# A change to a kernel

A Trainium2 kernel in Tile for eight cores. Each change is traced through the code before it is run; then its result is given, and at the end why.

## The reference

~~~python
import numpy as np
import jax
import jax.numpy as jnp
def _softmax(x, axis=-1):
    return jax.nn.softmax(x, axis=axis)
def _gelu(x):
    return jax.nn.gelu(x, approximate=True)
def _silu(x):
    return jax.nn.silu(x)
def _sigmoid(x):
    return jax.nn.sigmoid(x)
def _layernorm(x, axis=-1, eps=1e-05):
    m = jnp.mean(x, axis=axis, keepdims=True)
    v = jnp.var(x, axis=axis, keepdims=True)
    return (x - m) / jnp.sqrt(v + eps)
def _scatter_add(tgt, idx, src, axis=0):
    return tgt.at[idx].add(src)
def _segment_sum(src, seg, n):
    return jax.ops.segment_sum(src, seg, n)
kernel_name = 'mk_prb_d1_jaxref_r8_150ec5'
def setup_float32(seed: int=0):
    np.random.seed(seed)
    _w = jnp.asarray
    def _L0_attn_setup():
        import jax, jax.numpy as jnp
        import numpy as np
        B, S, D, H = (2, 128, 128, 16)
        DK = D // H
        DE = D // 8
        SCALE = 1.0 / float(np.sqrt(DK))
        def _reference_tuple_inner(X, Wq, Wk, Wv, Wo, We):
            b, s, d = X.shape
            h, dk = (H, d // H)
            ctx = X @ We.T
            influence = jnp.einsum('bqe,bke->bqk', ctx, ctx)
            def heads(W):
                return (X @ W.T).reshape(b, s, h, dk).transpose(0, 2, 1, 3)
            Q, K, V = (heads(Wq), heads(Wk), heads(Wv))
            scores = jnp.einsum('bhqd,bhkd->bhqk', Q, K) * SCALE + 0.1 * influence[:, None]
            attn = jax.nn.softmax(scores, axis=-1)
            out = jnp.einsum('bhqk,bhkd->bhqd', attn, V)
            out = out.transpose(0, 2, 1, 3).reshape(b, s, d) @ Wo.T
            return (out, attn)
        key = jax.random.key(0)
        ks = jax.random.split(key, 6)
        p = lambda k, shape: jax.random.normal(k, shape, dtype=jnp.float32) * 0.02
        return {'X': jax.random.normal(ks[0], (B, S, D), dtype=jnp.float32), 'Wq': p(ks[1], (D, D)), 'Wk': p(ks[2], (D, D)), 'Wv': p(ks[3], (D, D)), 'Wo': p(ks[4], (D, D)), 'We': p(ks[5], (DE, D))}
    _L0_attn_in = _L0_attn_setup()
    def _L0_ffn_setup():
        import jax, jax.numpy as jnp
        import numpy as np
        NUM_EXPERTS = 8
        TOP_K = 2
        key = jax.random.key(0)
        ks = jax.random.split(key, 6)
        B, S, D, F = (2, 256, 128, 512)
        E = NUM_EXPERTS
        sd = 1.0 / np.sqrt(D)
        sf = 1.0 / np.sqrt(F)
        return {'x': jax.random.normal(ks[0], (B, S, D), dtype=jnp.float32), 'gate_w': jax.random.normal(ks[1], (E, D), dtype=jnp.float32) * sd, 'w1': jax.random.uniform(ks[2], (F, E, D), dtype=jnp.float32, minval=-sd, maxval=sd), 'b1': jax.random.uniform(ks[3], (E, F), dtype=jnp.float32, minval=-sd, maxval=sd), 'w2': jax.random.uniform(ks[4], (D, E, F), dtype=jnp.float32, minval=-sf, maxval=sf), 'b2': jax.random.uniform(ks[5], (E, D), dtype=jnp.float32, minval=-sf, maxval=sf)}
    _L0_ffn_in = _L0_ffn_setup()
    _d = {'L0_attn_X': _L0_attn_in['X'], 'L0_attn_Wq': _L0_attn_in['Wq'], 'L0_attn_Wk': _L0_attn_in['Wk'], 'L0_attn_Wv': _L0_attn_in['Wv'], 'L0_attn_Wo': _L0_attn_in['Wo'], 'L0_attn_We': _L0_attn_in['We'], 'L0_ffn_gate_w': _L0_ffn_in['gate_w'], 'L0_ffn_w1': _L0_ffn_in['w1'], 'L0_ffn_b1': _L0_ffn_in['b1'], 'L0_ffn_w2': _L0_ffn_in['w2'], 'L0_ffn_b2': _L0_ffn_in['b2']}
    _x0 = _d['L0_attn_X']
    _d['L0_attn_X'] = jax.random.normal(jax.random.fold_in(jax.random.key(0), 1), (32, 256, 128), dtype=_x0.dtype)
    del _x0
    return _d
def reference_float32(L0_attn_X, L0_attn_Wq, L0_attn_Wk, L0_attn_Wv, L0_attn_Wo, L0_attn_We, L0_ffn_gate_w, L0_ffn_w1, L0_ffn_b1, L0_ffn_w2, L0_ffn_b2):
    def _L0_attn_ref(X, Wq, Wk, Wv, Wo, We):
        import jax, jax.numpy as jnp
        import numpy as np
        B, S, D, H = (2, 128, 128, 16)
        DK = D // H
        DE = D // 8
        SCALE = 1.0 / float(np.sqrt(DK))
        def _reference_tuple_inner(X, Wq, Wk, Wv, Wo, We):
            b, s, d = X.shape
            h, dk = (H, d // H)
            ctx = X @ We.T
            influence = jnp.einsum('bqe,bke->bqk', ctx, ctx)
            def heads(W):
                return (X @ W.T).reshape(b, s, h, dk).transpose(0, 2, 1, 3)
            Q, K, V = (heads(Wq), heads(Wk), heads(Wv))
            scores = jnp.einsum('bhqd,bhkd->bhqk', Q, K) * SCALE + 0.1 * influence[:, None]
            attn = jax.nn.softmax(scores, axis=-1)
            out = jnp.einsum('bhqk,bhkd->bhqd', attn, V)
            out = out.transpose(0, 2, 1, 3).reshape(b, s, d) @ Wo.T
            return (out, attn)
        return _reference_tuple_inner(X, Wq, Wk, Wv, Wo, We)[0]
    def _L0_ffn_ref(x, gate_w, w1, b1, w2, b2):
        import jax, jax.numpy as jnp
        import numpy as np
        NUM_EXPERTS = 8
        TOP_K = 2
        logits = jnp.einsum('bsd,ed->bse', x, gate_w)
        probs = jax.nn.softmax(logits, axis=-1)
        topk_probs, topk_idx = jax.lax.top_k(probs, TOP_K)
        oh = jax.nn.one_hot(topk_idx, NUM_EXPERTS, dtype=x.dtype)
        h = jnp.einsum('bsd,fed,bske->bskf', x, w1, oh)
        h = h + jnp.take(b1, topk_idx, axis=0)
        h = jax.nn.gelu(h)
        y = jnp.einsum('bskf,def,bske->bskd', h, w2, oh)
        y = y + jnp.take(b2, topk_idx, axis=0)
        out = jnp.sum(y * topk_probs[..., None], axis=-2)
        return out
    x = L0_attn_X
    xn = _layernorm(x, axis=-1)
    x = x + _L0_attn_ref(xn, L0_attn_Wq, L0_attn_Wk, L0_attn_Wv, L0_attn_Wo, L0_attn_We) + _L0_ffn_ref(xn, L0_ffn_gate_w, L0_ffn_w1, L0_ffn_b1, L0_ffn_w2, L0_ffn_b2)
    return x
_drawn_inputs = setup_float32
def setup_float32(seed=0):
    import zlib
    import numpy as np
    out = dict(_drawn_inputs(seed))
    spreads = {}
    factors = {'L0_attn_Wq': 8.0,
     'L0_attn_Wk': 8.0,
     'L0_attn_Wv': 8.0,
     'L0_attn_Wo': 8.0,
     'L0_attn_We': 8.0,
     'L0_ffn_b1': 6.983,
     'L0_ffn_b2': 4.924}
    for name, (base, spread) in spreads.items():
        noise = np.random.default_rng([zlib.crc32(name.encode()), seed]).standard_normal(out[name].shape)
        drawn = base * np.exp(spread * noise) if base else spread * noise
        out[name] = jnp.asarray(drawn.astype(out[name].dtype))
    for name, factor in factors.items():
        out[name] = (out[name] * factor).astype(out[name].dtype)
    return out
def setup_inputs():
    return {k: jnp.asarray(v).astype(jnp.bfloat16) for k, v in setup_float32(0).items()}
def reference(**inputs):
    out = reference_float32(**{k: v.astype(jnp.float32) for k, v in inputs.items()})
    return jax.tree.map(lambda v: v.astype(jnp.bfloat16), out)
~~~

## The kernel

This version passes the check below. Parts that the changes do not touch are left out, as marked.

~~~python
import concourse.bass as bass
import concourse.tile as tile
from concourse import mybir
from concourse.libnrt import ArmIdentity
from concourse.kernels.custom_comms.operand import get_peer_info
BF = mybir.dt.bfloat16
F32 = mybir.dt.float32
U32 = mybir.dt.uint32
ALU = mybir.AluOpType
ACT = mybir.ActivationFunctionType
AX = mybir.AxisListType
ENG = mybir.EngineType
NB, S, D, H, DK, DE = 4, 256, 128, 16, 8, 16
NT = NB * S // 128
E, F = 8, 512
SCALE = 1.0 / (DK ** 0.5)
HT = NT // 2
CAP = 192
NSC = CAP * E // 128
# ... lines 20 to 28 stand in the diff
            "L0_ffn_w2": (None, ax, None), "L0_ffn_b1": (ax, None)}
def kernel(tc, ins, outs):
    nc = tc.nc
    out = outs[0]
    X = ins["L0_attn_X"]
    phys = {ArmIdentity(i, n=128).logical: ArmIdentity(i, n=128).pa for i in range(128)}
    with (
        tc.sbuf_pool(name="const", bufs=1) as cp,
        tc.sbuf_pool(name="work", bufs=3) as wp,
        tc.sbuf_pool(name="probs", bufs=6) as pp,
        tc.tile_pool(name="dram", bufs=1, space=bass.MemoryType.DRAM) as dp,
        tc.psum_pool(name="ps_s", bufs=3) as ps_s,
        tc.psum_pool(name="ps_m", bufs=1) as ps_m,
# ... lines 42 to 48 stand in the diff
        def pair_of_banks():
            t = ps_s.tile([128, 2, 512], F32, name="hd", tag="sp")
            return t[:, 0, :], t[:, 1, :]
        with tc.collective(replica_groups=[list(range(8))], shared_outs=[wall[:], every[:]], sems=3) as cc:
          with tc.manual_schedule(engines={ENG.Activation, ENG.PE}):
            x_sb = cp.tile([128, NT, D], BF, name="x_sb")
# ... lines 55 to 61 left out
            b2n = cp.tile([E, D], BF, name="b2n")
# ... lines 63 to 77 left out
            nc.scalar.activation(out=warm[:], in_=epsb[:], func=ACT.Sqrt)
            aq = cp.tile([128, H, 32], BF, name="aq")
# ... lines 80 to 91 stand in the diff
            nc.gpsimd.memset(ident[:], 1.0)
            nc.gpsimd.affine_select(out=ident[:], in_=ident[:], pattern=[[-1, 128]], compare_op=ALU.is_equal,
                                    fill=0.0, base=0, channel_multiplier=1)
# ... lines 95 to 99 left out
            nc.gpsimd.affine_select(out=su[:], in_=ones[:], pattern=[[1, 128]], compare_op=ALU.is_gt,
                                    fill=0.0, base=0, channel_multiplier=-1)
            ce = cp.tile([128, 2, E], F32, name="ce")
            ce4 = ce[:].rearrange("p r (i j) -> p r i j", j=2)
# ... lines 104 to 111 stand in the diff
            hd = [pair_of_banks() for _ in range(3)]
            tw = scratch(BF)
            nc.tensor.transpose(tw[:, 0:128], wnat[:, 1, :], ident[:])
            nc.tensor.transpose(tw[:, 256:280], wegn[:], ident[0:24, 0:24])
            nc.tensor.transpose(tw[:, 128:256], wnat[:, 0, :], ident[:])
            web = tw[:, 256:256 + DE].unsqueeze(1).to_broadcast([128, H, DE])
# ... lines 118 to 124 stand in the diff
                    nc.vector.bn_stats(out=st[:, t, :], in_=x_sb[:, t, :])
            def emit_ag(t0, t1):
                for t in range(t0, t1):
                    nc.vector.bn_aggr(out=mv[:, t, :], in_=st[:, t, :])
                sl = slice(t0, t1)
                nc.scalar.activation(out=rstd[:, sl], in_=mv[:, sl, 1], func=ACT.Sqrt, bias=epsb[:])
            def emit_norm(t0, t1):
# ... lines 132 to 143 stand in the diff
                b, g = divmod(n, 4)
                rhs = xnT[:, 2 * b:2 * b + 2, :].rearrange("p t q -> p (t q)")
                qp = scratch().rearrange("p (i q) -> p i q", i=2)
                kp = qp[:, 0, :] if kbank is None else kbank[:, 0:S]
# ... lines 148 to 157 left out
            def emit_s(n):
                sps = [ps_s.tile([128, 2, 2, S], F32, name="sp") for _ in range(2)]
                for kt in range(2):
                    for j in range(4):
                        nc.tensor.matmul(sps[j // 2][:, j % 2, kt, :], lhsT=qk[32 * j:32 * j + 32, n, 0, kt * 128:kt * 128 + 128],
                                         rhs=qk[32 * j:32 * j + 32, n, 1, :], start=True, stop=True)
                for jp in range(2):
                    pt = pp.tile([128, 2, 2, S], BF, name="pt")
                    pts[2 * n + jp] = (pt, sps[jp])
            def emit_exp(u):
                pt, sp = pts[u]
                nc.scalar.activation(out=pt[:], in_=sp[:], func=ACT.Exp, scale=SCALE)
            rc = cp.tile([128, NB, 2, H], F32, name="rc")
            on = cp.tile([128, NB, 2, H, DK], BF, name="on")
            def emit_av(u):
                n, jp = divmod(u, 2)
                b, g = divmod(n, 4)
                pt, _ = pts.pop(u)
                for jj in range(2):
                    h = 4 * g + jp * 2 + jj
                    for qt in range(2):
                        for kt in range(2):
                            nc.tensor.matmul(av_bank[:, qt, h, :], lhsT=pt[:, jj, kt, qt * 128:qt * 128 + 128],
                                             rhs=vaug[:, 2 * b + kt, h, :], start=(kt == 0), stop=(kt == 1))
                if u % 8 == 7:
                    emit_on(b)
            def emit_on(b):
# ... lines 185 to 203 stand in the diff
                    nc.tensor.matmul(vp[:, i, :, :], lhsT=xnT[:, 4 * hf + i, :], rhs=wvT[:], start=True, stop=True)
                nc.vector.tensor_copy(out=vaug[:, 4 * hf:4 * hf + 4, :, 0:DK], in_=vp)
            head = tc.manual_schedule(engines={ENG.DVE})
# ... lines 207 to 223 left out
            emit_s(0)
            emit_norm(2, 8)
            ev = emit_qk(1, act=True)
            emit_xt(2, 4, hd[2][0])()
            emit_xt(4, 8, hd[2][1])()
# ... lines 229 to 235 stand in the diff
            lg = cp.tile([128, NT, E], F32, name="lg")
            nc.vector.tensor_copy(out=lg[:], in_=lg_ps)
            w1d = cp.tile([128, 4, D], BF, name="w1d")
            nc.gpsimd.tensor_tensor(out=w1d[:], in0=w1n[:], in1=w1n[:, :, D - 1:D].to_broadcast([128, 4, D]), op=ALU.subtract)
            def emit_expert_weights():
# ... lines 241 to 247 left out
                cc.remote_dma_broadcast_einops(wall[:], mine[:], remote_sem=cc.sems[0], repeat="R p f -> S p R f")
                cc.wait_inc(cc.sems[0], 16, acquire=[wall[:]])
# ... lines 250 to 272 left out
            nc.vector.tensor_tensor(out=oh[:].rearrange("p k t e -> p (k t) e"),
                                    in0=iota8[:].unsqueeze(1).to_broadcast([128, 2 * NT, E]),
                                    in1=mif[:].rearrange("p k t -> p (k t)").unsqueeze(2).to_broadcast([128, 2 * NT, E]), op=ALU.is_equal)
            ms = cp.tile([128, 2, HT, E], BF, name="ms")
            nc.vector.tensor_tensor(out=ms[:].rearrange("p h t e -> p (h t) e"), in0=oh[:, 0, :, :], in1=oh[:, 1, :, :], op=ALU.add)
            emit_v(0)
# ... lines 279 to 285 stand in the diff
                bc = [128, NT, E]
                nc.vector.scalar_tensor_tensor(out=q[:], in0=r[:], scalar=float(NSC), in1=ce[:, 0:1, :].to_broadcast(bc), op0=ALU.mult, op1=ALU.add)
                nc.vector.scalar_tensor_tensor(out=q1[:], in0=r[:], scalar=128.0, in1=ce[:, 1:2, :].to_broadcast(bc), op0=ALU.is_ge, op1=ALU.mult)
                nc.vector.tensor_scalar(out=q2[:], in0=r[:], scalar1=float(CAP), scalar2=float(FAR), op0=ALU.is_ge, op1=ALU.mult)
                nc.vector.tensor_tensor(out=q[:], in0=q[:], in1=q1[:], op=ALU.add)
                nc.vector.tensor_tensor(out=q[:], in0=q[:], in1=q2[:], op=ALU.add)
                for k in range(2):
# ... lines 293 to 301 stand in the diff
                        for p in scs:
                            tc.declare_no_dep(i.ins, p.ins, reason="slots of different assignments are different rows")
                        scs.append(i)
                nc.sync.dma_start(out=xt[:].rearrange("p s d -> p (s d)"), in_=dst[:, :].rearrange("(p s) d -> p (s d)", p=128))
            def emit_route():
                pf = av_flat[:, 0:NT * E].rearrange("p (h t e) -> p h t e", h=2, e=E)
                nc.tensor.matmul(pf, lhsT=su[:], rhs=ms[:], start=True, stop=False)
                for tt in range(HT - 1):
                    n = HT - 1 - tt
                    nc.tensor.matmul(pf[:, :, tt + 1:HT, :], lhsT=ones[:], rhs=ms[:, :, tt:tt + 1, :].to_broadcast([128, 2, n, E]),
                                     start=False, stop=(tt == HT - 2))
# ... lines 313 to 326 stand in the diff
                                        in1=sm[:].unsqueeze(1).to_broadcast([128, 2, NT]), op=ALU.mult)
# ... lines 328 to 334 stand in the diff
                    nc.tensor.transpose(gt[0:E, t * 128:t * 128 + 128], gateb[:, t, :], ident[:])
# ... lines 336 to 362 stand in the diff
                                         start=(c == 0), stop=(c == 3))
                for c in range(4):
                    for j in range(2):
# ... lines 366 to 406 stand in the diff
                nc.vector.scalar_tensor_tensor(out=ok[:, 0:na], in0=rcf, scalar=1.0 / DEN[0], in1=ok[:, 0:na], op0=ALU.is_le, op1=ALU.mult)
                nc.vector.tensor_scalar(out=ok[:, na:NOK], in0=idx[:].rearrange("p k t -> p (k t)"), scalar1=float(FAR), scalar2=None, op0=ALU.is_lt)
                nc.vector.tensor_reduce(out=cnt[:], in_=ok[:], axis=AX.X, op=ALU.add)
                nc.vector.tensor_copy(out=cntb[:], in_=cnt[:])
# ... lines 411 to 497 stand in the diff
                if n and n % 4 == 0:
                    held.append(2 * n)
                else:
# ... lines 501 to 541 stand in the diff
~~~

## The check

Each version is built for the chip and then run in the instruction-level simulator with its race detector on. The run must end, and the outputs must be finite and agree with the reference within bounds. A version can fail by a data race, a semaphore race, a deadlock, NaN or inf, wrong values, a read of memory that it has not written, or a refusal by the build. The simulator fills memory that was never written with NaN and refuses most reads of bytes that still belong to an earlier tile. Tile gives a tile its slot at its first write; tiles of one tag take their slots in the order in which the code first writes them, while other ready work may be reordered; a deadlock over slots is found when the kernel is built.

## Change 1, to the kernel above

~~~diff
--- before.py
+++ after.py
@@ -20,9 +20,9 @@
 EW = 2 * F
 FAR = 1 << 20
 PASSES = 3
+ROW = D + 2 + 2 * E
 DEN = (1e-25, 1e30)
 NG = 16
-PRE = 10
 def input_shard_spec():
     ax = ("core_a", "core_b", "hbm")
     return {"L0_attn_X": (ax, None, None), "L0_ffn_w1": (None, ax, None),
@@ -42,7 +42,8 @@
     ):
         wall = cp.tile([128, E, EW], BF, name="wall")
         every = cp.tile([128, 8, NB, 2 * D], BF, name="every")
-        av_bank = ps_m.tile([128, 2, H, DK + 1], F32, name="av_bank")
+        av_full = ps_m.tile([128, 512], F32, name="av_full")
+        av_bank = av_full[:, 0:2 * H * (DK + 1)].rearrange("p (q h r) -> p q h r", q=2, h=H)
         misc = ps_m.tile([128, 512], F32, name="misc")
         def scratch(dt=F32):
             return misc[:] if dt == F32 else misc[:].bitcast(BF)
@@ -80,12 +81,11 @@
             ak = cp.tile([128, H, 32], BF, name="ak")
             nc.vector.memset(aq[:], 0.0)
             nc.vector.memset(ak[:], 0.0)
-            zt = cp.tile([128, NSC * D], BF, name="zt")
+            zt = cp.tile([128, NSC * ROW], BF, name="zt")
             nc.vector.memset(zt[:], 0.0)
-            G = cp.tile([128, 2, NT, D], BF, name="G")
-            nc.vector.memset(G[:], 0.0)
-            Xs = [dp.tile([128 * NSC, D], BF, name=f"Xs{h}") for h in range(2)]
-            Ys = [dp.tile([128 * NSC, D], BF, name=f"Ys{h}") for h in range(2)]
+            Xs = [dp.tile([128 * NSC, ROW], BF, name=f"Xs{h}") for h in range(2)]
+            xn = cp.tile([128, NT, ROW], BF, name="xn")
+            xnf = xn[:].bitcast(F32)
             for h in range(2):
                 nc.sync.dma_start(out=Xs[h][:, :].rearrange("(p s) d -> p (s d)", p=128), in_=zt[:])
             ident = cp.tile([128, 128], BF, name="ident")
@@ -104,8 +104,18 @@
             nc.gpsimd.iota(ce4[:, 0, :, :], pattern=[[3, E // 2], [1, 2]], base=0, channel_multiplier=0, allow_small_or_imprecise_dtypes=True)
             nc.gpsimd.iota(ce4[:, 1, :, :], pattern=[[0, E // 2], [64 * NSC - 1, 2]], base=2 - 128 * NSC, channel_multiplier=0,
                            allow_small_or_imprecise_dtypes=True)
+            nc.gpsimd.iota(xnf[:, :, D // 2:D // 2 + 1].rearrange("p (h t) o -> p h (t o)", h=2), pattern=[[0, 2], [128, HT]], base=-256,
+                           channel_multiplier=1, allow_small_or_imprecise_dtypes=True)
+            tokc = cp.tile([128, HT * 128], BF, name="tokc")
+            nc.gpsimd.iota(tokc[:], pattern=[[1, HT * 128]], base=-256, channel_multiplier=0, allow_small_or_imprecise_dtypes=True)
+            off = cp.tile([128, 2 * (PASSES - 1), NT], F32, name="off")
+            nc.gpsimd.memset(off[:], -4096.0)
+            for h in range(2):
+                for p in range(PASSES - 1):
+                    nc.gpsimd.memset(off[:, h * (PASSES - 1) + p, h * HT:h * HT + HT], float(-CAP * (p + 1)))
             vaug = cp.tile([128, NT, H, DK + 1], BF, name="vaug")
             nc.gpsimd.memset(vaug[:, :, :, DK:DK + 1], 1.0)
+            vflat = vaug[:].rearrange("p t h r -> p (t h r)")
             gT = cp.tile([128, E], BF, name="gT")
             wvT = cp.tile([128, D], BF, name="wvT")
             woT = cp.tile([128, D], BF, name="woT")
@@ -118,7 +128,6 @@
             st = cp.tile([128, NT, 6], F32, name="st")
             mv = cp.tile([128, NT, 2], F32, name="mv")
             rstd = cp.tile([128, NT], F32, name="rstd")
-            xn = cp.tile([128, NT, D], BF, name="xn")
             xnT = cp.tile([128, NT, 128], BF, name="xnT")
             def emit_st(t0, t1):
                 for t in range(t0, t1):
@@ -132,12 +141,12 @@
                 sl = slice(t0, t1)
                 nc.vector.reciprocal(out=rstd[:, sl], in_=rstd[:, sl])
                 for t in range(t0, t1):
-                    nc.vector.tensor_scalar(out=xn[:, t, :], in0=x_sb[:, t, :], scalar1=mv[:, t, 0:1],
+                    nc.vector.tensor_scalar(out=xn[:, t, 0:D], in0=x_sb[:, t, :], scalar1=mv[:, t, 0:1],
                                             scalar2=rstd[:, t:t + 1], op0=ALU.subtract, op1=ALU.mult)
             def emit_xt(t0, t1, bank):
                 tp = bank.bitcast(BF)
                 for t in range(t0, t1):
-                    nc.tensor.transpose(tp[:, (t - t0) * 128:(t - t0) * 128 + 128], xn[:, t, :], ident[:])
+                    nc.tensor.transpose(tp[:, (t - t0) * 128:(t - t0) * 128 + 128], xn[:, t, 0:D], ident[:])
                 return lambda: nc.vector.tensor_copy(out=xnT[:, t0:t1, :].rearrange("p t q -> p (t q)"), in_=tp[:, 0:128 * (t1 - t0)])
             qk = cp.tile([128, NG, 2, S], BF, name="qk")
             def emit_qk(n, kbank=None, act=False):
@@ -185,19 +194,17 @@
                 nc.vector.reciprocal(out=rc[:, b, :, :], in_=av_bank[:, :, :, DK])
                 nc.vector.tensor_tensor(out=on[:, b, :, :, :], in0=av_bank[:, :, :, 0:DK],
                                         in1=rc[:, b, :, :].unsqueeze(3).to_broadcast([128, 2, H, DK]), op=ALU.mult)
-            acc = cp.tile([128, NT, D], F32, name="acc")
             ot = cp.tile([128, NB, 2 * 128], BF, name="ot")
             def emit_fin1(b):
                 ps = scratch(BF)
                 for qt in range(2):
                     nc.tensor.transpose(ps[:, qt * 128:qt * 128 + 128], on[:, b, qt, :, :].rearrange("p h r -> p (h r)"), ident[:])
                 nc.vector.tensor_copy(out=ot[:, b, :], in_=ps[:, 0:256])
-            def emit_fin2(b):
-                fin = scratch()[:, 0:256].rearrange("p (t d) -> p t d", d=D)
-                for qt in range(2):
-                    nc.tensor.matmul(fin[:, qt, :], lhsT=ot[:, b, qt * 128:qt * 128 + 128], rhs=woT[:], start=True, stop=False)
-                    nc.tensor.matmul(fin[:, qt, :], lhsT=gateT[:, 2 * b + qt, :], rhs=b2n[:], start=False, stop=True)
-                nc.vector.tensor_tensor(out=acc[:, 2 * b:2 * b + 2, :], in0=fin, in1=x_sb[:, 2 * b:2 * b + 2, :], op=ALU.add)
+            fins = [av_full[:].rearrange("p (t d) -> p t d", d=D), misc[:].rearrange("p (t d) -> p t d", d=D)]
+            def emit_wo(h):
+                for t in range(HT):
+                    nc.tensor.matmul(fins[h][:, t, :], lhsT=ot[:, 2 * h + t // 2, (t % 2) * 128:(t % 2) * 128 + 128], rhs=woT[:], start=False, stop=False)
+                    nc.tensor.matmul(fins[h][:, t, :], lhsT=gateT[:, h * HT + t, :], rhs=b2n[:], start=False, stop=(h == 0))
             def emit_v(hf):
                 vp = scratch().rearrange("p (t h r) -> p t h r", t=4, h=H)
                 for i in range(4):
@@ -229,7 +236,7 @@
             emit_exp(0)
             ev()
             emit_exp(1)
-            av_flat = av_bank[:].rearrange("p q h r -> p (q h r)")
+            av_flat = av_full
             lg_ps = av_flat[:, 0:NT * E].rearrange("p (t e) -> p t e", e=E)
             for t in range(NT):
                 nc.tensor.matmul(lg_ps[:, t, :], lhsT=xnT[:, t, :], rhs=gT[:], start=True, stop=True)
@@ -279,7 +286,7 @@
             ex = cp.tile([128, NT, E], F32, name="ex")
             nc.vector.tensor_tensor(out=ex[:], in0=mx[:], in1=mx[:, :, 0:1].to_broadcast([128, NT, E]), op=ALU.subtract)
             idx = cp.tile([128, 2, NT], U32, name="idx")
-            xs = [cp.tile([128, NSC, D], BF, name=f"xs{h}") for h in range(2)]
+            xs = [cp.tile([128, NSC, ROW], BF, name=f"xs{h}") for h in range(2)]
             rk, q, q1, q2 = (cp.tile([128, NT, E], F32, name=f"rows{i}") for i in range(4))
             qm = cp.tile([128, 2, NT, E], F32, name="qm")
             def emit_rows(r, q, ix):
@@ -293,9 +300,9 @@
                     nc.vector.tensor_tensor(out=qm[:, k, :, :], in0=oh[:, k, :, :], in1=q[:], op=ALU.mult)
                 with nc.allow_low_precision("slot rows are integers, exact in every format used"):
                     nc.vector.tensor_reduce(out=ix[:], in_=qm[:], axis=AX.X, op=ALU.add)
-            def emit_scatter(h, ix, dst, xt):
+            def emit_scatter(tiles, ix, dst, xt):
                 scs = []
-                for t in range(h * HT, h * HT + HT):
+                for t in tiles:
                     for k in range(2):
                         i = nc.gpsimd.indirect_dma_start(out=dst[:, :], out_offset=bass.IndirectOffsetOnAxis(ap=ix[:, k, t:t + 1], axis=0),
                                                          in_=xn[:, t, :], in_offset=None, oob_is_err=False)
@@ -313,14 +320,17 @@
                 nc.vector.tensor_copy(out=rk[:], in_=pf.rearrange("p h t e -> p (h t) e"))
                 emit_rows(rk, q, idx)
                 nc.vector.memset(xn[:, :, D - 1:D], 1.0)
+            def emit_dispatch():
                 for h in range(2):
-                    emit_scatter(h, idx, Xs[h], xs[h])
-            pr = cp.tile([128, 2, NT], F32, name="pr")
+                    emit_scatter(range(h * HT, h * HT + HT), idx, Xs[h], xs[h])
+                nc.gpsimd.tensor_copy(out=xf[:], in_=x_sb[:])
             gateb = cp.tile([128, NT, E], BF, name="gateb")
             gateT = cp.tile([E, NT, 128], BF, name="gateT")
+            xf = cp.tile([128, NT, D], F32, name="xf")
             def emit_probs():
                 nc.scalar.activation(out=ex[:], in_=ex[:], func=ACT.Exp)
                 sm = cp.tile([128, NT], F32, name="sm")
+                pr = cp.tile([128, 2, NT], F32, name="pr")
                 nc.vector.tensor_reduce(out=sm[:], in_=ex[:], axis=AX.X, op=ALU.add)
                 nc.vector.reciprocal(out=sm[:], in_=sm[:])
                 nc.vector.tensor_tensor(out=pr[:], in0=ex[:, :, 0:2].rearrange("p t k -> p k t"),
@@ -328,7 +338,8 @@
                 gm = cp.tile([128, 2, NT, E], F32, name="gm")
                 nc.vector.tensor_tensor(out=gm[:].rearrange("p k t e -> p (k t) e"), in0=oh[:].rearrange("p k t e -> p (k t) e"),
                                         in1=pr[:].rearrange("p k t -> p (k t)").unsqueeze(2).to_broadcast([128, 2 * NT, E]), op=ALU.mult)
-                nc.vector.tensor_tensor(out=gateb[:], in0=gm[:, 0, :, :], in1=gm[:, 1, :, :], op=ALU.add)
+                nc.vector.tensor_tensor(out=xnf[:, :, D // 2 + 1:], in0=gm[:, 0, :, :], in1=gm[:, 1, :, :], op=ALU.add)
+                nc.vector.tensor_copy(out=gateb[:], in_=xnf[:, :, D // 2 + 1:])
             def emit_gatet():
                 gt = scratch(BF)
                 for t in range(NT):
@@ -336,27 +347,37 @@
                 nc.vector.tensor_copy(out=gateT[:].rearrange("p t q -> p (t q)"), in_=gt[0:E, :])
             xeT = [cp.tile([128, E, CAP], BF, name=f"xeT{h}") for h in range(2)]
             ys = [cp.tile([128, NSC, D], BF, name=f"ys{h}") for h in range(2)]
-            def emit_xet(x, xe, banks):
-                for i in range(2):
-                    xp = banks[i].bitcast(BF).rearrange("p (j q) -> p j q", q=128)
-                    for j in range(6):
-                        nc.tensor.transpose(xp[:, j, :], x[:, 6 * i + j, :], ident[:])
-                    x3 = xp[:, 0:6, :].rearrange("p (i j) q -> p i j q", j=3)
-                    xev = xe[:, 4 * i:4 * i + 4, :]
-                    nc.vector.tensor_copy(out=xev[:, :, 0:128].rearrange("p (i j) q -> p i j q", j=2), in_=x3[:, :, 0:2, :])
-                    nc.vector.tensor_copy(out=xev[:, :, 128:CAP].rearrange("p (i j) q -> p i j q", j=2),
-                                          in_=x3[:, :, 2, :].rearrange("p i (j q) -> p i j q", j=2))
+            def emit_xet(x, xe, i, bank):
+                xp = bank.bitcast(BF).rearrange("p (j q) -> p j q", q=128)
+                for j in range(6):
+                    nc.tensor.transpose(xp[:, j, :], x[:, 6 * i + j, 0:D], ident[:])
+                x3 = xp[:, 0:6, :].rearrange("p (i j) q -> p i j q", j=3)
+                xev = xe[:, 4 * i:4 * i + 4, :]
+                nc.vector.tensor_copy(out=xev[:, :, 0:128].rearrange("p (i j) q -> p i j q", j=2), in_=x3[:, :, 0:2, :])
+                nc.vector.tensor_copy(out=xev[:, :, 128:CAP].rearrange("p (i j) q -> p i j q", j=2),
+                                      in_=x3[:, :, 2, :].rearrange("p i (j q) -> p i j q", j=2))
+            xeT = [cp.tile([128, E, CAP], BF, name=f"xeT{h}") for h in range(2)]
+            comb = [cp.tile([128, NSC, HT * 128], BF, name=f"comb{h}") for h in range(2)]
+            def emit_comb(x, cm):
+                xsf = x[:].bitcast(F32)
+                gl = wp.tile([128, E // 2], F32, name="gl", bufs=2)
+                for j in range(2):
+                    for i in range(E // 2):
+                        nc.vector.tensor_copy(out=gl[64 * j:64 * j + 64, i:i + 1], in_=xsf[64 * j:64 * j + 64, 3 * i + 2, D // 2 + 1 + 2 * i + j:D // 2 + 2 + 2 * i + j])
+                for c in range(NSC):
+                    i, j = divmod(c, 3)
+                    g = gl[:, i:i + 1] if j == 2 else xsf[:, c, D // 2 + 1 + 2 * i + j:D // 2 + 2 + 2 * i + j]
+                    nc.vector.tensor_scalar(out=cm[:, c, :], in0=tokc[:], scalar1=xsf[:, c, D // 2:D // 2 + 1], scalar2=g, op0=ALU.is_equal, op1=ALU.mult)
             hTs = {}
-            def emit_h(xe, e):
+            def emit_h(xe, e, tag="hT", bufs=5):
                 hp = ps_s.tile([128, 4, 256], F32, name="hp", tag="sp")
                 for c in range(4):
                     nc.tensor.matmul(hp[:, c, 0:CAP], lhsT=wall[:, e, c * 128:c * 128 + 128], rhs=xe[:, e, :], start=True, stop=True)
-                hT = wp.tile([128, 4, CAP], BF, name="hT", bufs=5)
+                hT = wp.tile([128, 4, CAP], BF, name="hT", tag=tag, bufs=bufs)
                 nc.scalar.activation(out=hT[:], in_=hp[:, :, 0:CAP], func=ACT.Gelu_apprx_tanh)
-                hTs[e] = hT
-            def emit_y(y, i):
-                yp = scratch().rearrange("p (s d) -> p s d", d=D)
-                hs = [hTs.pop(2 * i + j) for j in range(2)]
+                return hT
+            def emit_y(i, hs, y):
+                yp = pair_of_banks()[0].rearrange("p (s d) -> p s d", d=D)
                 for j in range(2):
                     for c in range(4):
                         nc.tensor.matmul(yp[:, j, :], lhsT=hs[j][:, c, 0:128], rhs=wall[:, 2 * i + j, F + c * 128:F + c * 128 + 128],
@@ -366,41 +387,26 @@
                         nc.tensor.matmul(yp[64 * j:64 * j + 64, 2, :], lhsT=hs[j][:, c, 128:CAP],
                                          rhs=wall[:, 2 * i + j, F + c * 128:F + c * 128 + 128], start=(c == 0), stop=(c == 3))
                 nc.vector.tensor_copy(out=y[:, 3 * i:3 * i + 3, :], in_=yp[:, 0:3, :])
-            def emit_experts(x, xe, y):
-                emit_xet(x, xe, pair_of_banks())
-                emit_h(xe, 0)
-                emit_h(xe, 1)
-                for i in range(E // 2):
-                    if i < E // 2 - 1:
-                        emit_h(xe, 2 * i + 2)
-                        emit_h(xe, 2 * i + 3)
-                    emit_y(y, i)
-            def emit_gather(h, ix, y, src, g):
-                nc.sync.dma_start(out=src[:, :].rearrange("(p s) d -> p (s d)", p=128), in_=y[:].rearrange("p s d -> p (s d)"))
-                for t in range(h * HT, h * HT + HT):
-                    for k in range(2):
-                        nc.gpsimd.indirect_dma_start(out=g[:, k, t, :], out_offset=None, in_=src[:, :],
-                                                     in_offset=bass.IndirectOffsetOnAxis(ap=ix[:, k, t:t + 1], axis=0), oob_is_err=False)
-            ysum = cp.tile([128, NT, D], F32, name="ysum")
-            def emit_ysum(h, g, o, add=None):
-                for t in range(h * HT, h * HT + HT):
-                    if add is None:
-                        nc.vector.tensor_scalar(out=o[:, t, :], in0=g[:, 0, t, :], scalar1=pr[:, 0, t:t + 1], scalar2=None, op0=ALU.mult)
-                    for k in range(0 if add else 1, 2):
-                        nc.vector.scalar_tensor_tensor(out=o[:, t, :], in0=g[:, k, t, :], scalar=pr[:, k, t:t + 1], in1=o[:, t, :],
-                                                       op0=ALU.mult, op1=ALU.add)
-            early = {4: emit_gatet, 6: lambda: emit_fin2(0), 10: lambda: emit_fin2(1), 14: lambda: emit_fin2(2)}
-            late = {0: emit_expert_weights, 3: lambda: emit_v(1), 5: lambda: emit_fin1(0),
-                    11: lambda: emit_ysum(0, G, ysum), 13: lambda: emit_fin1(2)}
+            def emit_c(fin, cm, y, i, start=False, stop=False):
+                for t in range(HT):
+                    for c in range(3 * i, 3 * i + 3):
+                        nc.tensor.matmul(fin[:, t, :], lhsT=cm[:, c, t * 128:t * 128 + 128], rhs=y[:, c, :],
+                                         start=(start and c == 3 * i), stop=(stop and c == 3 * i + 2))
+            early = {4: emit_gatet}
+            late = {0: emit_expert_weights, 5: lambda: emit_fin1(0), 6: lambda: emit_v(1), 9: lambda: emit_fin1(1),
+                    13: lambda: emit_fin1(2), 14: lambda: [emit_xet(xs[0], xeT[0], i, scratch()) for i in range(2)] + [emit_comb(xs[0], comb[0])],
+                    15: lambda: [emit_xet(xs[1], xeT[1], i, scratch()) for i in range(2)] + [emit_comb(xs[1], comb[1])]}
             held = []
+            emit_probs()
             emit_route()
+            emit_dispatch()
             head.__exit__(None, None, None)
             NOK = NB * 2 * H + 2 * NT
-            def emit_guard():
+            flag = cp.tile([1, 1], mybir.dt.int32, name="flag")
+            def emit_flag():
                 ok = cp.tile([128, NOK], F32, name="ok")
                 cnt = cp.tile([128, 1], F32, name="cnt")
                 cntb = cp.tile([128, 1], BF, name="cntb")
-                flag = cp.tile([1, 1], mybir.dt.int32, name="flag")
                 na = NB * 2 * H
                 rcf = rc[:].rearrange("p b t h -> p (b t h)")
                 nc.vector.tensor_scalar(out=ok[:, 0:na], in0=rcf, scalar1=1.0 / DEN[1], scalar2=None, op0=ALU.is_ge)
@@ -411,87 +417,112 @@
                 fp = scratch()
                 nc.tensor.matmul(fp[0:1, 0:1], lhsT=cntb[:], rhs=ones[:, 0:1], start=True, stop=True)
                 nc.vector.tensor_copy(out=flag[:], in_=fp[0:1, 0:1])
+            def emit_guard():
                 bad = nc.values_load(flag[0:1, 0:1], min_val=0, max_val=128 * NOK)
                 with tc.If(bad < 128 * NOK):
                     emit_general()
             def emit_general():
-                rcg = cp.tile([128, 2, H], F32, name="rcg")
                 ong = cp.tile([128, 2, D], BF, name="ong")
-                otg = cp.tile([128, 2 * 128], BF, name="otg")
-                qkg = cp.tile([128, 4, 2, S], BF, name="qkg")
+                qkg = cp.tile([128, 2, S], BF, name="qkg")
+                vg = cp.tile([128, 2, 4 * (DK + 1)], BF, name="vg")
                 with tc.For_i(0, NB) as b:
-                    nc.vector.tensor_copy(out=qkg[:], in_=qk[:, bass.ds(b * 4, 4), :, :])
-                    for g in range(4):
+                    with tc.For_i(0, 4) as g:
+                        nc.vector.tensor_copy(out=qkg[:].unsqueeze(1), in_=qk[:, bass.ds(b * 4 + g, 1), :, :])
+                        for kt in range(2):
+                            nc.vector.tensor_copy(out=vg[:, kt, :], in_=vflat[:, bass.ds(b * (2 * H * (DK + 1)) + g * (4 * (DK + 1)) + kt * H * (DK + 1), 4 * (DK + 1))])
                         for qt in range(2):
-                            pg = wp.tile([128, 4, S], BF, name="pg")
+                            pg = wp.tile([128, 4, S], BF, name="pg", bufs=2)
                             for jp in range(2):
                                 sp = pair_of_banks()
                                 top = wp.tile([128, 2], F32, name="top")
                                 for jj in range(2):
                                     rows = slice(32 * (2 * jp + jj), 32 * (2 * jp + jj) + 32)
-                                    nc.tensor.matmul(sp[jj][:, 0:S], lhsT=qkg[rows, g, 1, qt * 128:qt * 128 + 128],
-                                                     rhs=qkg[rows, g, 0, :], start=True, stop=True)
+                                    nc.tensor.matmul(sp[jj][:, 0:S], lhsT=qkg[rows, 1, qt * 128:qt * 128 + 128], rhs=qkg[rows, 0, :], start=True, stop=True)
                                     nc.vector.tensor_reduce(out=top[:, jj:jj + 1], in_=sp[jj][:, 0:S], axis=AX.X, op=ALU.max)
                                 nc.vector.tensor_scalar(out=top[:], in0=top[:], scalar1=-SCALE, scalar2=None, op0=ALU.mult)
                                 for jj in range(2):
                                     nc.scalar.activation(out=pg[:, 2 * jp + jj, :], in_=sp[jj][:, 0:S], func=ACT.Exp, scale=SCALE,
                                                          bias=top[:, jj:jj + 1])
-                            tp = scratch(BF).rearrange("p (j k q) -> p j k q", j=4, k=2)
+                            tp = pair_of_banks()[0].bitcast(BF).rearrange("p (j k q) -> p j k q", j=4, k=2)
                             for j in range(4):
                                 for kt in range(2):
                                     nc.tensor.transpose(tp[:, j, kt, :], pg[:, j, kt * 128:kt * 128 + 128], ident[:])
-                            pgt = wp.tile([128, 4, 2, 128], BF, name="pgt")
+                            pgt = wp.tile([128, 4, 2, 128], BF, name="pgt", bufs=2)
                             nc.vector.tensor_copy(out=pgt[:], in_=tp)
+                            ag = scratch()[:, 0:4 * (DK + 1)].rearrange("p (j r) -> p j r", r=DK + 1)
                             for j in range(4):
                                 for kt in range(2):
-                                    nc.tensor.matmul(av_bank[:, qt, 4 * g + j, :], lhsT=pgt[:, j, kt, :],
-                                                     rhs=vaug[:, bass.ds(b * 2 + kt, 1), 4 * g + j, :], start=(kt == 0), stop=(kt == 1))
-                    nc.vector.reciprocal(out=rcg[:], in_=av_bank[:, :, :, DK])
-                    nc.vector.tensor_tensor(out=ong[:].rearrange("p q (h r) -> p q h r", h=H), in0=av_bank[:, :, :, 0:DK],
-                                            in1=rcg[:].unsqueeze(3).to_broadcast([128, 2, H, DK]), op=ALU.mult)
+                                    nc.tensor.matmul(ag[:, j, :], lhsT=pgt[:, j, kt, :], rhs=vg[:, kt, j * (DK + 1):(j + 1) * (DK + 1)],
+                                                     start=(kt == 0), stop=(kt == 1))
+                            rcg = wp.tile([128, 4], F32, name="rcg")
+                            nc.vector.reciprocal(out=rcg[:], in_=ag[:, :, DK])
+                            nc.vector.tensor_tensor(out=ong[:, qt, bass.ds(g * 32, 32)].rearrange("p (j r) -> p j r", j=4), in0=ag[:, :, 0:DK],
+                                                    in1=rcg[:].unsqueeze(2).to_broadcast([128, 4, DK]), op=ALU.mult)
                     ps = scratch(BF)
                     for qt in range(2):
                         nc.tensor.transpose(ps[:, qt * 128:qt * 128 + 128], ong[:, qt, :], ident[:])
-                    nc.vector.tensor_copy(out=otg[:], in_=ps[:, 0:256])
-                    fin = scratch()[:, 0:256].rearrange("p (t d) -> p t d", d=D)
-                    for qt in range(2):
-                        nc.tensor.matmul(fin[:, qt, :], lhsT=otg[:, qt * 128:qt * 128 + 128], rhs=woT[:], start=True, stop=False)
-                        nc.tensor.matmul(fin[:, qt, :], lhsT=gateT[:, bass.ds(b * 2 + qt, 1), :], rhs=b2n[:], start=False, stop=True)
-                    nc.vector.tensor_tensor(out=acc[:, bass.ds(b * 2, 2), :], in0=fin, in1=x_sb[:, bass.ds(b * 2, 2), :], op=ALU.add)
-                rkp = cp.tile([128, NT, E], F32, name="rkp")
+                    nc.vector.tensor_copy(out=ot[:, bass.ds(b, 1), :], in_=ps[:, 0:256].unsqueeze(1))
+                rkg = cp.tile([128, NT, E], F32, name="rkg")
                 neg = cp.tile([128, NT, E], F32, name="neg")
-                ixp = cp.tile([128, 2, NT], U32, name="ixp")
-                gx = cp.tile([128, 2, NT, D], BF, name="gx")
-                Xg = dp.tile([128 * NSC, D], BF, name="Xg")
-                Yg = dp.tile([128 * NSC, D], BF, name="Yg")
-                nc.vector.tensor_copy(out=rkp[:], in_=rk[:])
-                with tc.For_i(1, PASSES):
-                    nc.vector.tensor_scalar(out=rkp[:], in0=rkp[:], scalar1=float(-CAP), scalar2=None, op0=ALU.add)
-                    nc.vector.tensor_scalar(out=neg[:], in0=rkp[:], scalar1=0.0, scalar2=float(NB * S), op0=ALU.is_lt, op1=ALU.mult)
-                    nc.vector.tensor_tensor(out=rkp[:], in0=rkp[:], in1=neg[:], op=ALU.add)
-                    emit_rows(rkp, q, ixp)
-                    nc.vector.memset(gx[:], 0.0)
-                    for h in range(2):
+                ixg = cp.tile([128, 2, NT], U32, name="ixg")
+                xg = cp.tile([128, NSC, ROW], BF, name="xg")
+                xeg = cp.tile([128, E, CAP], BF, name="xeg")
+                yg = cp.tile([128, NSC, D], BF, name="yg")
+                cg = cp.tile([128, NSC, HT * 128], BF, name="cg")
+                Xg = dp.tile([128 * NSC, ROW], BF, name="Xg")
+                with tc.For_i(0, 2) as h:
+                    with tc.For_i(0, PASSES - 1) as p:
+                        nc.vector.tensor_tensor(out=rkg[:], in0=rk[:], op=ALU.add,
+                                                in1=off[:, bass.ds(h * (PASSES - 1) + p, 1), :].rearrange("p o t -> p (o t)").unsqueeze(2).to_broadcast([128, NT, E]))
+                        nc.vector.tensor_scalar(out=neg[:], in0=rkg[:], scalar1=0.0, scalar2=8192.0, op0=ALU.is_lt, op1=ALU.mult)
+                        nc.vector.tensor_tensor(out=rkg[:], in0=rkg[:], in1=neg[:], op=ALU.add)
+                        emit_rows(rkg, q, ixg)
                         nc.sync.dma_start(out=Xg[:, :].rearrange("(p s) d -> p (s d)", p=128), in_=zt[:])
-                        emit_scatter(h, ixp, Xg, xs[h])
-                        emit_experts(xs[h], xeT[h], ys[h])
-                        emit_gather(h, ixp, ys[h], Yg, gx)
-                        emit_ysum(h, gx, acc, add=True)
+                        emit_scatter(range(NT), ixg, Xg, xg)
+                        emit_comb(xg, cg)
+                        for i, bank in enumerate(pair_of_banks()):
+                            emit_xet(xg, xeg, i, bank)
+                        for i in range(E // 2):
+                            emit_y(i, [emit_h(xeg, 2 * i + j, "hg", 2) for j in range(2)], yg)
+                        fg = scratch().rearrange("p (t d) -> p t d", d=D)
+                        for t in range(HT):
+                            for c in range(NSC):
+                                nc.tensor.matmul(fg[:, t, :], lhsT=cg[:, c, t * 128:t * 128 + 128], rhs=yg[:, c, :], start=(c == 0), stop=(c == NSC - 1))
+                        nc.vector.tensor_tensor(out=xf[:, bass.ds(h * HT, HT), :], in0=fg, in1=xf[:, bass.ds(h * HT, HT), :], op=ALU.add)
+            ob = cp.tile([128, NB, 2 * D], BF, name="ob")
+            ov = out[:, :, :].rearrange("(r b) (p t) d -> p r b (t d)", r=8, t=2)
+            def emit_out(h):
+                bs = slice(2 * h, 2 * h + 2)
+                for b in range(2 * h, 2 * h + 2):
+                    nc.vector.tensor_tensor(out=ob[:, b, :].rearrange("p (t d) -> p t d", d=D), in0=fins[h][:, 2 * (b % 2):2 * (b % 2) + 2, :],
+                                            in1=xf[:, 2 * b:2 * b + 2, :], op=ALU.add)
+                nc.sync.dma_start(out=ov[:, 0, bs, :], in_=ob[:, bs, :])
+                for arm in tc.SwitchCoreId([ENG.Pool, ENG.SP], n=128):
+                    rank = arm.logical % 8
+                    if rank:
+                        peer = get_peer_info(arm.pa, phys[arm.logical - rank])
+                        cc.remote_dma(every[:, rank, bs, :], ob[:, bs, :], remote_sem=cc.sems[1 + h], pid=peer.peer_pid,
+                                      routing_id=peer.peer_routing_id, dma_engine_mask=peer.peer_dma_mask)
+                    else:
+                        n = 0
+                        for r in range(1, 8):
+                            n += bin(get_peer_info(phys[arm.logical + r], arm.pa).peer_dma_mask).count("1")
+                        cc.wait_inc(cc.sems[1 + h], n, acquire=[every[:, 1:8, bs, :]])
+                        for b in range(2 * h, 2 * h + 2):
+                            nc.sync.dma_start(out=ov[:, 1:8, b, :], in_=every[:, 1:8, b, :])
             def step(n):
-                if n and n + 1 < NG and n + 1 != PRE:
+                if n and n + 1 < NG:
                     emit_s(n + 1)
                 if n:
                     emit_exp(2 * n + 1)
-                if n and n + 1 < NG and n + 1 != PRE:
+                if n and n + 1 < NG:
                     emit_exp(2 * n + 2)
-                if n == 2:
-                    emit_probs()
                 for u in held:
                     emit_av(u)
                 held.clear()
                 if n in early:
                     early[n]()
-                if n and n != PRE:
+                if n:
                     emit_av(2 * n - 1)
                 if n + 3 < NG:
                     emit_qk(n + 3)
@@ -501,41 +532,39 @@
                     emit_av(2 * n)
                 if n in late:
                     late[n]()
-            for n in range(PRE):
-                step(n)
-            for h in range(2):
-                if h == 0:
-                    emit_av(2 * PRE - 1)
-                    emit_fin1(1)
-                emit_experts(xs[h], xeT[h], ys[h])
-                emit_gather(h, idx, ys[h], Ys[h], G)
-            emit_s(PRE)
-            emit_exp(2 * PRE)
-            for n in range(PRE, NG):
+            for n in range(NG):
                 step(n)
             emit_av(2 * NG - 1)
             emit_fin1(NB - 1)
-            emit_fin2(NB - 1)
+            def pair_h(k):
+                h, i = divmod(k, E // 2)
+                for e in (2 * i, 2 * i + 1):
+                    hTs[h, e] = emit_h(xeT[h], e)
+            def pair_y(k):
+                h, i = divmod(k, E // 2)
+                emit_y(i, [hTs.pop((h, 2 * i + j)) for j in range(2)], ys[h])
+            def pair_c(k):
+                h, i = divmod(k, E // 2)
+                emit_c(fins[h], comb[h], ys[h], i, start=(i == 0), stop=(k == E - 1))
+            ys = [cp.tile([128, NSC, D], BF, name=f"ys{h}") for h in range(2)]
+            emit_flag()
+            pair_h(0)
+            for k in range(3):
+                pair_h(k + 1)
+                pair_y(k)
+                if k:
+                    pair_c(k - 1)
           emit_guard()
-          emit_ysum(1, G, ysum)
-          ob = cp.tile([128, NB, 2 * D], BF, name="ob")
-          ov = out[:, :, :].rearrange("(r b) (p t) d -> p r b (t d)", r=8, t=2)
-          for h in range(2):
-            bs = slice(2 * h, 2 * h + 2)
-            for b in range(2 * h, 2 * h + 2):
-                nc.vector.tensor_tensor(out=ob[:, b, :], in0=acc[:, 2 * b:2 * b + 2, :].rearrange("p t d -> p (t d)"),
-                                        in1=ysum[:, 2 * b:2 * b + 2, :].rearrange("p t d -> p (t d)"), op=ALU.add)
-            for arm in tc.SwitchCoreId([ENG.Pool, ENG.SP], n=128):
-                rank = arm.logical % 8
-                if rank:
-                    peer = get_peer_info(arm.pa, phys[arm.logical - rank])
-                    cc.remote_dma(every[:, rank, bs, :], ob[:, bs, :], remote_sem=cc.sems[1 + h], pid=peer.peer_pid,
-                                  routing_id=peer.peer_routing_id, dma_engine_mask=peer.peer_dma_mask)
-                else:
-                    n = 0
-                    for r in range(1, 8):
-                        n += bin(get_peer_info(phys[arm.logical + r], arm.pa).peer_dma_mask).count("1")
-                    cc.wait_inc(cc.sems[1 + h], n, acquire=[every[:, 1:8, bs, :]])
-                    for b in range(2 * h, 2 * h + 2):
-                        nc.sync.dma_start(out=ov[:, 1:8, b, :], in_=every[:, 1:8, b, :])
-            nc.scalar.dma_start(out=ov[:, 0, bs, :], in_=ob[:, bs, :])
+          with tc.manual_schedule(engines={ENG.Activation, ENG.PE}):
+            for k in range(3, E):
+                if k < E - 1:
+                    pair_h(k + 1)
+                pair_y(k)
+                pair_c(k - 1)
+                if k == E // 2:
+                    emit_wo(0)
+                    emit_out(0)
+                if k == E - 2:
+                    emit_wo(1)
+            pair_c(E - 1)
+          emit_out(1)
~~~

### Trace

1. Hunks in order.
 - Constants: `ROW = D + 2 + 2 * E` = 146 added, `PRE` removed.
 - `av_full` takes a whole PSUM bank, with `av_bank` as a view of its first 288 columns. `zt`, `Xs`, `xn` and `xs` rows widen to 146. `Ys` and `G` go.
 - New constants `tokc`, `off`, and token numbers in `xnf[:, :, 64]`.
 - `emit_fin2` is replaced by `emit_wo` into `fins`, two views of [128, 4, 128] on `av_full` and `misc`.
 - Gates go into `xnf[:, :, 65:]`; `emit_probs` moves before `emit_route`; `emit_dispatch` and `xf` are new.
 - `emit_comb` builds a combine matrix, `emit_y` moves to tag "sp", `emit_c` multiplies by it and accumulates into `fins`.
 - Guard split into `emit_flag` and `emit_guard`; the general path is rewritten; `emit_out` replaces the tail; experts run after all attention.

2. Do the wide rows fit together? 146 bf16 are 73 fp32: words 0 to 63 hold the 128 features, word 64 the token number, words 65 to 72 the eight gates. The iota writes word 64; `in0=gm[:, 0, :, :], in1=gm[:, 1, :, :]` fills 65 to 72. `emit_norm` writes `xn[:, t, 0:D]`, and the memset of column 127 leaves the tail alone. Every byte of the row has a writer before `emit_dispatch`, which follows `emit_probs` and `emit_route` in code order.

3. Are token numbers exact? The iota gives -256 + 128t + p, t in 0..3 within each half. `tokc` in bf16 holds -256..255, all integers of magnitude at most 256, which bf16 represents. Column t*128 + p matches the same token. An empty slot holds the zero row: its token number 0 matches one column, but its gate is 0, so that product is 0. Closed by `op0=ALU.is_equal, op1=ALU.mult`.

4. Does `gl` select the right expert? Slots s = 3i and 3i+1 hold the first 128 tokens of experts 2i and 2i+1; s = 3i+2 holds the overflow of expert 2i+j in partitions 64j to 64j+63. For c = 2: i = 0, j = 2, `g = gl[:, 0:1]`, filled from gates 65 and 66 in the two halves. For c = 4: i = 1, j = 1, word 65 + 3, the gate of expert 3. All agree with `emit_xet`. The scalars are fp32 [128, 1] pointers, which VectorE accepts.

5. Could the attention steps use something late? `emit_v(1)` moves to step 6; V tiles 4 to 7 are first read for u = 16, emitted at step 8. `emit_fin1(0)` at step 5 follows u = 7 (step 4); `emit_fin1(1)` at 9 follows u = 15 (step 8); `emit_fin1(2)` at 13 follows u = 23 (step 12). `emit_fin1(3)` follows `emit_av(31)`. These orders hold. With `PRE` gone, step 9 now emits `emit_s(10)` and `emit_exp(20)`, and step 10 emits `emit_av(19)`, so no unit is missed.

6. PSUM slots: three "sp" slots of two banks plus `av_full` and `misc` make eight banks. After attention, `pair_h(0)` takes two slots, `pair_h(1)` two more as the gelus release, then `emit_y` takes one. Each hp slot is released by its gelu, which needs only an hT buffer; five exist and at most four hT are live (pairs k and k+1). No cycle appears. The duplicate `xeT` and `ys` have first versions that nothing shown writes, so those never take a slot.

7. `misc` as `fins[1]`: is scratch used after accumulation begins? `emit_flag` and the general path use `scratch()` before k = 5, where `pair_c(4)` first writes `fins[1]`. `emit_y` no longer uses scratch. `fins[0]` is open across `emit_guard`, but the general path never writes `av_full`. Closed.

8. Now the accumulation itself. `fins[h]` has four regions t of 128 fp32 columns in one 2 KiB bank. The code:
 `for t in range(HT):` / `for c in range(3 * i, 3 * i + 3):` / `start=(start and c == 3 * i)`.
 The caller passes `start=(i == 0)`. So at i = 0 there are four matmuls with start, one per t, not one per bank. What does each clear? The Trainium skill's PSUM page says a first matmul clears the written bits over the whole bank for the quadrants it writes, whichever bytes it covers, and that a later matmul without the flag overwrites where the bit is clear.

9. Trip k = 0 of `pair_c`, h = 0, i = 0.
 - t = 0: c = 0 starts, columns 0-127 are written and their bits set; c = 1, 2 add.
 - t = 1: c = 0 starts and clears the bank's bits, columns 0-127 included; then columns 128-255 are set.
 - t = 2: the same, leaving only columns 256-383 set.
 - t = 3: the same, leaving only columns 384-511 set.
 The data of t = 0, 1, 2 are still present, but their bits are clear.

10. Trip `pair_c(1)`, i = 1, start False. t = 0, c = 3: the bit is clear, so columns 0-127 are overwritten and the sum from experts 0 and 1 is gone; c = 4, 5 add. t = 1 and t = 2 lose theirs likewise. t = 3 adds properly. Trips i = 2 and 3 add everywhere. For h = 1, `pair_c(4)` has i = 0 and repeats the loss in `misc`. All output rows are 128 partitions, so no quadrant escapes.

11. Does something else restore those sums? `emit_wo` runs with `start=False` after them, adding attention and `gateT` times `b2n`; it does not recompute experts 0 and 1. `xf` holds `x_sb` only, unless the guard's general path runs, and that path handles overflow passes only. In it, `fg` finishes each t over all c before the next t, so the start per t is harmless there; `emit_c` instead returns to each t after the others have started.

12. Size of the loss: with two experts of eight per token, a good share of tokens use expert 0 or 1. An expert's output before its gate is of order 0.25 per element, so the missing terms are a few hundredths to a tenth against outputs of order one, in six of eight token tiles. All values stay finite: overwritten columns hold real products.

13. Remaining places. `emit_out` reads one PSUM operand with `xf` in SBUF, legal for VectorE; each half has its own semaphore, `cc.sems[1 + h]`, with one wait as before. `emit_wo(0)` follows `pair_c(3)` at k = 4, and `emit_out(0)` follows it. `emit_wo(1)` at k = 6 follows `pair_c(5)`, and `pair_c(7)` closes the bank before `emit_out(1)`. The left-out lines do not touch the flags of `emit_c`.

14. Weighing: the lost first pair in `emit_c` occurs on every schedule, since PE order is fixed and the flags are in the code. No race, deadlock or illegal operand was found ahead of it. The forecast is that the run ends with finite but wrong outputs; the doubt left is whether the error clears the bounds of the check.

Verdict before the run: it gives wrong values (chance of passing: 8 in 100).

### Result

The version produced NaN or inf.

~~~text
concourse.bass_interp.WorkerFailure: Worker process crashed during simulation: 4 (exit code 1), 5 (exit code 1)
Worker 4 raised bass_rust.NonfiniteError: xn_151 has 6 nan elements, 0.03210616438356164%
(The other workers' errors are in this exception's `raised`, and on stderr.)
~~~

## Trying a fix

Worker 4's check of `xn_151` finds 6 NaN; 6 / 0.0003210616 = 18688 = 128 * 146, one tile `xn[:, t, :]` with `ROW` 146, as `emit_scatter` reads it in bf16. The words 65 to 72 hold fp32 gates, written by `out=xnf[:, :, D // 2 + 1:]`. Read as bf16, a gate's low half is raw mantissa bits, and a pattern with bits 7 to 14 set can be a NaN. Token numbers have zero low halves. A repair can leave gates without low bits: rounding through `gateb` first does so, and `emit_comb` writes bf16 anyway, so its products stay the same. `Xs`, `xs` and `xg` inherit the clean rows. Steps 8 to 10 hold too: four starts per bank lose earlier sums, so only t = 0 may start.

~~~diff
--- before.py
+++ after.py
@@ -339,6 +339,6 @@
                 nc.vector.tensor_tensor(out=gm[:].rearrange("p k t e -> p (k t) e"), in0=oh[:].rearrange("p k t e -> p (k t) e"),
                                         in1=pr[:].rearrange("p k t -> p (k t)").unsqueeze(2).to_broadcast([128, 2 * NT, E]), op=ALU.mult)
-                nc.vector.tensor_tensor(out=xnf[:, :, D // 2 + 1:], in0=gm[:, 0, :, :], in1=gm[:, 1, :, :], op=ALU.add)
-                nc.vector.tensor_copy(out=gateb[:], in_=xnf[:, :, D // 2 + 1:])
+                nc.vector.tensor_tensor(out=gateb[:], in0=gm[:, 0, :, :], in1=gm[:, 1, :, :], op=ALU.add)
+                nc.vector.tensor_copy(out=xnf[:, :, D // 2 + 1:], in_=gateb[:])
             def emit_gatet():
                 gt = scratch(BF)
@@ -392,5 +392,5 @@
                     for c in range(3 * i, 3 * i + 3):
                         nc.tensor.matmul(fin[:, t, :], lhsT=cm[:, c, t * 128:t * 128 + 128], rhs=y[:, c, :],
-                                         start=(start and c == 3 * i), stop=(stop and c == 3 * i + 2))
+                                         start=(start and t == 0 and c == 3 * i), stop=(stop and c == 3 * i + 2))
             early = {4: emit_gatet}
             late = {0: emit_expert_weights, 5: lambda: emit_fin1(0), 6: lambda: emit_v(1), 9: lambda: emit_fin1(1),
~~~

A bf16 value widened to fp32 has a zero low half, so no 16-bit view of the row can hold a NaN from a finite gate. In each bank the single start clears the bits; the first products of t = 1, 2, 3 then overwrite and later ones add. No tile or semaphore is added. The risk left is a fault that the early crash hid, in the new output path or in the PSUM order around the guard. Chance of passing: 72 in 100.

The patched version stopped with an error in the simulator.

~~~text
concourse.bass_interp.WorkerFailure: Worker process crashed during simulation: 1 (exit code 1), 2 (exit code 1), 3 (exit code 1), 6 (exit code 1), 7 (exit code 1)
Worker 1 raised RuntimeError: I-1711: start=False matmul into av_full_113 outside an open accumulation group in that PSUM bank (none started, already stopped, or the data belongs to another group): missing start=True?
(The other workers' errors are in this exception's `raised`, and on stderr.)
~~~

### A second try, on top of the first

The NaN of `xn_151` no longer stops the run; the first try's gate repair holds, but its accumulation repair fell short. The message names a `start=False` matmul into `av_full_113` outside an open group; `fins[0]` is the only such use that the try altered. The message names no code line. `emit_wo(0)` stops at t = 0 through `stop=(h == 0)` and goes on at t = 1 with `start=False`; `emit_c` would do likewise in `misc` at `pair_c(7)`. Also, the lone start covers only columns 0 to 127. A repair must open all 512 columns and stop once, on the bank's last matmul, as `emit_route` does for its columns. A zero product from `zt` opens the bank and adds nothing; both stops move to t = 3.

~~~diff
--- before.py
+++ after.py
@@ -205,5 +205,5 @@
                 for t in range(HT):
                     nc.tensor.matmul(fins[h][:, t, :], lhsT=ot[:, 2 * h + t // 2, (t % 2) * 128:(t % 2) * 128 + 128], rhs=woT[:], start=False, stop=False)
-                    nc.tensor.matmul(fins[h][:, t, :], lhsT=gateT[:, h * HT + t, :], rhs=b2n[:], start=False, stop=(h == 0))
+                    nc.tensor.matmul(fins[h][:, t, :], lhsT=gateT[:, h * HT + t, :], rhs=b2n[:], start=False, stop=(h == 0 and t == HT - 1))
             def emit_v(hf):
                 vp = scratch().rearrange("p (t h r) -> p t h r", t=4, h=H)
@@ -389,8 +389,10 @@
                 nc.vector.tensor_copy(out=y[:, 3 * i:3 * i + 3, :], in_=yp[:, 0:3, :])
             def emit_c(fin, cm, y, i, start=False, stop=False):
+                if start:
+                    nc.tensor.matmul(fin, lhsT=zt[:, 0:128], rhs=zt[:, 0:HT * D].rearrange("p (t d) -> p t d", d=D), start=True, stop=False)
                 for t in range(HT):
                     for c in range(3 * i, 3 * i + 3):
                         nc.tensor.matmul(fin[:, t, :], lhsT=cm[:, c, t * 128:t * 128 + 128], rhs=y[:, c, :],
-                                         start=(start and t == 0 and c == 3 * i), stop=(stop and c == 3 * i + 2))
+                                         start=False, stop=(stop and t == HT - 1 and c == 3 * i + 2))
             early = {4: emit_gatet}
             late = {0: emit_expert_weights, 5: lambda: emit_fin1(0), 6: lambda: emit_v(1), 9: lambda: emit_fin1(1),
~~~

Each bank now has one group: a start over all 512 columns, then only adds, then one stop on the last matmul before `emit_out` reads. `emit_route` uses the same form and ran. The output of 512 fp32 columns fits one bank, and `zt` holds 1752 zero columns in bf16. The risk left is a later fault in `emit_out`, or a group kept open across `emit_guard` that the simulator treats otherwise. Chance of passing: 80 in 100.

The patched version passed the check.

The run confirms both repairs together, though no chip ran the patched version. Rounding the gates quiets the check; the combine products stay the same, since `cm` rounds to bf16 anyway, and only the rows' fp32 gate precision is given up. The first try's single start per bank already kept every sum on a chip, by the PSUM page; the second try's zero product and moved stops change no sum there, and the moved stops only satisfy the simulator's group check. The second message fits the early stop in `emit_wo(0)`. "A repair must open all 512 columns" is too strong: by the PSUM page one start clears the whole bank.

## Why change 1 failed

Two rules decide. The simulator checks most operands that are read for nonfinite values, in the dtype of the view through which they are read; the scatter reads `xn[:, t, :]` with no bitcast, so as bf16, and the count in the first message fits that. Before the change `xn` held only bf16 features and the probabilities stayed in `pr`, a tile of their own. Only the check objects to the bf16 copy: its source and destination were both BF, so it casts nothing, and `emit_comb` reads the gates back as fp32.

The second message shows the other rule: in the simulator's group check, a matmul with `start=False` needs an open group in its bank. The removed `emit_fin2` opened and closed each region before it went on to the next. On a chip the stop has no observable effect, by the PSUM page, so the early stops harm only the simulated run; the repeated starts lose sums on a chip.

The trace in hindsight. Step 2 is where it went wrong. It closed on "Every byte of the row has a writer", without asking under which dtype the scatter reads those bytes.

Steps 8 to 10 found another real fault, the repeated starts in `emit_c`. The crash came first, so no run showed it. The patched version has one start per bank. Unlike the NaN, that fault would harm a chip.

Step 13 says that `pair_c(7)` "closes the bank". It looked at the order of calls and not at `stop=(h == 0)` and `stop=(stop and c == 3 * i + 2)`, which end the group at t = 0 with three regions to go. The first try left both as they were.

Step 5 also errs: `held.append(2 * n)` at step 8 delays u = 16 to step 9; its conclusion stands. Step 11's "handles overflow passes only" leaves out that the general path also recomputes `ot`; its point about experts 0 and 1 stands. Step 12's sizes were guesses. Step 14's forecast that the run ends with finite outputs was false, and its "No race, deadlock or illegal operand was found ahead of it" rests on what step 2 passed over.

To carry over. When a change packs fp32 fields into a bf16 tile, check the dtype of every access that covers those bytes, copies and DMAs included, since the simulator can see NaN in half of a sound fp32 number. When several regions of one PSUM bank on the same quadrants accumulate in turns, check that the bank is started once and stopped once there, at the last matmul.
